# A change to a kernel

A Trainium2 kernel in raw Bass. Each change is traced through the code before it is run; then its result is given, and at the end why.

## The inputs

From the reference program:

~~~python
kernel_name = 'mk_gnn_preln_d2_gnn_r8_5acd78'
~~~

The reference program's inputs, by name, type and shape:

~~~text
x: float32 [12500, 64]
src: int32 [212500]
dst: int32 [212500]
edge_attr_16: float32 [212500, 16]
edge_type_8: int32 [212500]
L0_gnn_edge_matrix: float32 [8, 4096]
L0_gnn_w_ih: float32 [192, 64]
L0_gnn_w_hh: float32 [192, 64]
L0_gnn_b_ih: float32 [192]
L0_gnn_b_hh: float32 [192]
L1_gnn_W_att1: float32 [144, 144]
L1_gnn_b_att1: float32 [144]
L1_gnn_W_att2: float32 [1, 144]
L1_gnn_b_att2: float32 [1]
L1_gnn_W_lin: float32 [64, 64]
L1_gnn_b_lin: float32 [64]
L1_gnn_W_ih: float32 [192, 64]
L1_gnn_b_ih: float32 [192]
L1_gnn_W_hh: float32 [192, 64]
L1_gnn_b_hh: float32 [192]
~~~

## The kernel

This version passes the check below. Parts that the changes do not touch are left out, as marked.

~~~python
import concourse.bass as bass
from concourse import mybir
from contextlib import ExitStack
P = 128
N_NODES = 12500
N_EDGES = 212500
HID = 64
ATTR = 16
TYPES = 8
GATES = 3 * HID
H1 = 2 * HID + ATTR
BANK = 512
N_WIN = -(-N_NODES // P)
NW = 4 * -(-N_WIN // 4)
N_KEYS = NW
LAST_NODES = N_NODES - (N_WIN - 1) * P
COLS = 1664
SLOTS = P * COLS
TILES = SLOTS // P
LAST_COLS = N_EDGES - (P - 1) * COLS
N_PAD = SLOTS - N_EDGES
PAD_KEY = N_WIN * P
GV = 4
NS = 4
BODY = GV * NS
VISITS = BODY * -(-(-(-N_EDGES // P) + N_WIN - 1) // BODY)
LOOPS = VISITS // BODY
CS = 6
C_BODY = GV * CS
C_VISITS = C_BODY * -(-VISITS // C_BODY)
C_LOOPS = C_VISITS // C_BODY
VTAB = max(VISITS, C_VISITS)
VCHUNK = VTAB // 4
HW = N_WIN - 1
ROW_ONE = H1 + HID
ROW_SRC = ROW_ONE + 1
ROW = ROW_SRC + 1
REC0 = 2
REC1 = 3
BLOCKS = COLS // P
IDS = 4
BIG = float(1 << 20)
MASKED = float(1 << 100)
PARTS = 3
PW = PARTS * H1 // 2
EARLY = 8
PAIRS = [(a, w) for a in range(PARTS) for w in range(PARTS)][:-1]
BIAS0 = HID + GATES
BIAS = BIAS0 + HID + GATES + HID
AT_BLOCK = P // ATTR
AT_BLOCKS = TILES // AT_BLOCK
AT_LOOPS = AT_BLOCKS // 2
VGROUPS = VTAB // GV
EPS = 1.0e-5
SORT_COLS = 16
SORT_ROW = ATTR + IDS
KEPT = 128
IDX = 32
TILE_GROUPS = TILES // GV
TILE_LOOPS = TILE_GROUPS // NS
COUNT_LOOPS = N_KEYS // NS
STREAMS = 4
HALVES = 2
R_STEP = HALVES * 4 + 1
STREAM_TILES = TILES // (STREAMS * HALVES)
RANK_LOOPS = STREAM_TILES // NS
G_LOOPS = NW // 4
G_PAIRS = 10
PAIR_LOOPS = NW // 2 // G_PAIRS
H_SLOTS = 5
FIRST_W = 20
T_PAIRS = NW // 2
AT_SQRT, AT_FLAG, AT_COUNTS, AT_SORT, AT_TURN, AT_BOUND = 7, 13, 16, 19, (22, 24), (27, 30, 32)
G_GROUP = 5
N_GROUPS = NW // 2 // G_GROUP
G_DEV, G_SQ, G_VAR, G_ROOT, G_SCALE = (G_GROUP + n for n in (1, 2, 3, 4, 6))
G_LAG = 2 * G_GROUP + 3
G_RECS = 28
G_BANK = (2, 3, 7)
G_SLOTS = NW // 2 + G_LAG + 2
G_STORE = G_LAG + 5
RSQRT_BITS = 0x5f3759df
ROWS_A = 16 * ((P - 1) // 16)
class Chain:
    def __init__(self, eng, sem):
        self.eng, self.sem = eng, sem
        self.base = self.k = self.i = self.per = 0
    def body(self, i, per):
        if not self.per:
            self.base += self.k
        self.i, self.per, self.k = i, per, 0
    def end_body(self):
        assert self.k == self.per, (self.k, self.per)
        self.k = 0
    def end_loop(self, n):
        self.base += n * self.per
        self.i = self.per = self.k = 0
    def do(self, ins):
        self.k += 1
        ins.then_inc(self.sem, 1)
        return self.base + self.i * self.per + self.k
    def need(self, mark):
        self.eng.wait_ge(self.sem, mark)
    def link(self, ins):
        self.need(self.do(ins))
def first(i):
    return isinstance(i, int) and i == 0
def build(nc, x, src, dst, attr, etype, edge_matrix, w_ih0, w_hh0, b_ih0, b_hh0,
          w_att1, b_att1, w_att2, b_att2, w_lin, b_lin, w_ih1, b_ih1, w_hh1, b_hh1, out):
    f32, i32, bf16, u16 = mybir.dt.float32, mybir.dt.int32, mybir.dt.bfloat16, mybir.dt.uint16
    ALU = mybir.AluOpType
    ACT = mybir.ActivationFunctionType
    AX = mybir.AxisListType
    ENG = mybir.EngineType
    ds = bass.ds
    ctx = ExitStack()
    def sb(name, shape, dt=f32):
        return ctx.enter_context(nc.sbuf_tensor(name, shape, dt))
    def sem(name):
        return ctx.enter_context(nc.semaphore(name))
    def sems(name, n):
        return [sem(f"{name}{j}") for j in range(n)]
    def dram(name, shape, dt=f32):
        return nc.dram_tensor(name, shape, dt, kind="Internal").ap()
    def regs(engine, tab, v, top, n=GV):
        _, r = nc.values_load_multi_w_load_instructions(
            tab[0:1, ds(v, n)], engines=(engine,), min_val=0, max_val=top,
            skip_runtime_bounds_check_because="the table's entries are bounded when it is made")
        return r
    def per_group(t, a):
        return t.unsqueeze(2).to_broadcast([P, GV, a])
    with ctx:
# ... lines 133 to 153 left out
        wbase_all = sb("wbase", [P, 1 + VTAB])
        wbase = wbase_all[:, 1:1 + VTAB]
# ... lines 156 to 160 left out
        RING = 8700
# ... lines 162 to 170 left out
        AT = sb("AT", [P, TYPES * HID])
# ... lines 172 to 178 left out
        iota_b = sb("iota_b", [P, P], bf16)
# ... lines 180 to 201 left out
        before = sb("before", [P, 1], i32)
        out_of_order = sb("out_of_order", [P, 1])
        at = [0]
        def part(t, n, limit):
            at[0] += n
            assert at[0] <= limit, at[0]
            return t[:, at[0] - n:at[0]]
# ... lines 209 to 239 left out
        def groups(t, n, k, limit=RING):
            return part(t, n * GV * k, limit).rearrange("p (s u k) -> p s u k", s=n, u=GV)
        def marks(n=NS):
            return part(ring, n * GV, RING).rearrange("p (s u) -> p s u", s=n)
        def onehots(n=NS):
            return part(ring, n * GV * P // 2, RING).bitcast(bf16).rearrange("p (s u k) -> p s u k", s=n, u=GV)
        h0m = ring[:, 6780:6780 + H_SLOTS * 2 * P].rearrange("p (s u n) -> p s u n", s=H_SLOTS, u=2)
        at[0] = 0
        A_D = groups(ring, NS, P)
# ... lines 249 to 251 left out
        A_H = part(ring, 2 * HALVES * STREAMS * N_KEYS // 2, RING).bitcast(bf16).rearrange("p (b h s w) -> p b h s w", b=2, h=HALVES, s=STREAMS)
# ... lines 253 to 260 left out
        B_D = onehots()
        B_DT = groups(ring, NS, P)
# ... lines 263 to 269 left out
        C_N, C_STb = onehots(CS), onehots(CS)
        C_S = groups(ring, CS, P)
        C_W = groups(ring, 2, HID + 1)
        sel = part(ring, GV * P // 2, RING).bitcast(bf16)
        C_PT = part(ring, P, RING).bitcast(bf16).rearrange("p (s n) -> p s n", s=2)
        C_parts = part(ring, CS * PARTS * GV // 2, RING).bitcast(bf16).rearrange("p (s k) -> p s k", s=CS)
        C_kl = part(ring, CS * GV, RING).rearrange("p (s u) -> p s u", s=CS)
# ... lines 277 to 282 left out
        C_V = groups(rows_mem, CS, ROW, NW * (HID + ROW_ONE) - N_WIN * PW)
# ... lines 284 to 292 left out
        def pairs(n):
            return part(ring, 4 * n, RING).rearrange("p (s u n) -> p s u n", s=2, u=2)
# ... lines 295 to 302 left out
        banks = ctx.enter_context(nc.psum_tensor("banks", [P, 8 * BANK], f32))
        bank = [banks[:, j * BANK:(j + 1) * BANK] for j in range(8)]
        bank_b = [b.bitcast(bf16) for b in bank]
        def four(b, k):
            return b[:, 0:4 * k].rearrange("p (u k) -> p u k", u=4)
        def by_window(j):
            return banks[:, j * BANK:(j + 2) * BANK].rearrange("p (u n) -> p u n", u=2)
        def two(b, k):
            return b[:, 0:2 * k].rearrange("p (u k) -> p u k", u=2)
# ... lines 312 to 326 left out
            sem(f"d_{k}") for k in ("step", "attr", "ready", "sc", "free", "sent", "back", "ids"))
        t_st, t_keep, a_g = sems("t_st", 4), sems("t_keep", 2), sems("a_g", NS)
        b_in, b_sc, c_in = sems("b_in", NS), sems("b_sc", NS), sems("c_in", CS)
        at_in, at_st = sems("at_in", 2), sems("at_st", 2 * PARTS)
        at_T, at_cp, s_constb = sem("at_T"), sem("at_cp"), sem("s_constb")
        p_ones, p_raw, p_T, p_Tc, p_mm, p_q, p_p, p_back = (sem(f"p_{k}") for k in ("ones", "raw", "T", "Tc", "mm", "q", "p", "back"))
        p_st = sems("p_st", 2)
        t_T, t_Tc, t_mm, t_cp = (sem(f"t_{k}") for k in ("T", "Tc", "mm", "cp"))
        s_bd, s_bp = sem("s_bd"), sem("s_bp")
        n_in, s_fold, s_dev = sem("g1_in"), sem("s_fold"), sem("s_dev")
        a_D, a_mm = sem("a_D"), sem("a_mm")
        a_acc, a_zero, a_done = sem("a_acc"), sem("a_zero"), sem("a_done")
        b_D, b_pos, b_DT, b_DTc, b_hr, b_row = (sem(f"b_{k}") for k in ("D", "pos", "DT", "DTc", "hr", "row"))
        b_pad, b_padout, b_sent = sem("b_pad"), sem("b_padout"), sem("b_sent")
        c_add, c_mn, c_N, c_kl, c_S, c_St, c_STc, c_pre, c_sp, c_pt, c_pc, c_MKt, c_df, c_cr, c_mg, c_d, c_p, c_W, c_ag, c_acc = (
            sem(f"c_{k}") for k in ("add", "mn", "N", "kl", "S", "St", "STc", "pre", "sp", "pt", "pc", "MKt", "df", "cr", "mg", "d", "p", "W", "ag", "acc"))
        c_raw, c_s, c_mm = sem("c_raw"), sem("c_s"), sem("c_mm")
        kept = sem("kept")
        c_init, c_new, c_pen = sem("c_init"), sem("c_new"), sem("c_pen")
        g_T, g_Tc, g_mm, g_t, g_v, g_n, g_x = (sem(f"g0_{k}") for k in ("T", "Tc", "mm", "t", "v", "n", "x"))
        n_c = sem("g1_c")
        n_ones, s_final = sem("n_ones"), sem("s_final")
        N_CONST = 8
        N_CONSTB = 9
        N_CINIT = 8
        X_LOADS = [16, 32] + [0] * (CS - 2)
        H0_LOADS = [X_LOADS[j] + (16 * (NW // 2 // H_SLOTS) if j < H_SLOTS else 0) for j in range(CS)]
        C_LOADS = [H0_LOADS[j] + 16 * GV * C_LOOPS for j in range(CS)]
        def turn(eng, name):
            eng.sem_inc(turns[name], 1)
        em = edge_matrix.rearrange("t (m k) -> (t m) k", k=HID)
        whh1T = ring[0:HID, 3300:3300 + GATES]
        loads, turned = [], []
        def weight(pieces, n, outs):
            j = len(turned)
            t = ring[0:n, P * j:P * (j + 1)]
            for w, c in pieces:
                loads.append((t[:, c:c + w.shape[1]], w))
            end = max(c + w.shape[1] for w, c in pieces)
            turned.append((t[:, 0:end], n, end, outs))
            return t
# ... lines 368 to 383 left out
        WCOPIES = sum(len(outs) for _, _, _, outs in turned)
# ... lines 385 to 389 left out
        N_WDMA = len(loads) + len(rows_of) + 3
        N_PADDED = 5
        N_CLEAR = 9
        attrT_t = attrT_d.rearrange("(t k) p -> t k p", k=P)
        rows_t = rows_d.rearrange("(t p) k -> t p k", p=P)
        def tile_of(t, r):
            return t[ds(r, 1), :, :].rearrange("a p k -> (a p) k")
        def run_ticks(eng, tick, depth, ch=None, per=0, ns=NS, loops=LOOPS):
            def body(i, slots, alive):
                for s in slots:
                    tick(i, s, {k: ((s - k) % ns, i if s >= k else i - 1) for k in range(depth) if alive(s, k)})
            def straight(i, slots, alive):
                body(i, slots, alive)
                if ch:
                    ch.base, ch.k = ch.base + ch.k, 0
# ... lines 405 to 417 left out
        def written_out(tick, depth, n):
            for k in range(n + depth - 1):
                tick(k, {d: k - d for d in range(depth) if 0 <= k - d < n})
        def loop(eng, n, body, start=0):
            if start == 0:
                body(0)
                start = 1
            with eng.Fori(start, n) as i:
                body(i)
        def after(eng, s, t, j, back=0, slots=NS, incs=1):
            v = j * slots + (t + 1 - back)
            if not (isinstance(v, int) and v < 1):
                eng.wait_ge(s, v * incs)
        def after_c(eng, s, t, j, back=0, incs=1):
            after(eng, s, t, j, back, CS, incs)
        def after_g(eng, s, t, j, back=0, incs=1):
            after(eng, s, t, j, back, G_PAIRS, incs)
        def after2(eng, s, t, j, back=0, incs=1):
            after(eng, s, t, j, back, 2, incs)
        @block.sync
        def _(sp):
# ... lines 439 to 446 left out
            sp.dma_start(raw_lin[:, 0:1], b_lin.rearrange("(n a) -> n a", a=1), allow_slow_non_contiguous=True).then_inc(s_w, 16)
            sp.dma_start(w2bc[:, :], w_att2[0:1, :].to_broadcast([P, H1])).then_inc(s_w, 16)
            sp.dma_start(b2bc[:, :], b_att2.rearrange("(a n) -> a n", a=1).to_broadcast([P, 1])).then_inc(s_w, 16)
            sp.dma_start(xs[:, FIRST_W:N_WIN - 1, :], x[FIRST_W * P:whole, :].rearrange("(w p) f -> p w f", p=P)).then_inc(c_in[1], 16)
            sp.dma_start(xs[0:LAST_NODES, N_WIN - 1, :], x[whole:N_NODES, :]).then_inc(c_in[1], 16)
# ... lines 452 to 454 left out
            def copy_attr(done):
                sp.dma_start(attr_d[0:N_EDGES, :].rearrange("(a b) k -> a (b k)", a=500),
                             attr.rearrange("(a b) k -> a (b k)", a=500)).then_inc(done, 16)
            table_w = table.rearrange("(w p t) m -> w p (t m)", p=P, t=TYPES)
            def store_table(i):
                for s in range(2):
                    sp.wait_ge(t_Tc, 2 * i + s + 1)
                    sp.dma_start(h0T_d[:, (2 * i + s) * P:(2 * i + s + 1) * P], t_hT[0:HID, i % 2, s, :]).then_inc(t_keep[i % 2], 16)
                for s in range(2):
                    sp.wait_ge(t_cp, 2 * i + s + 1)
                    sp.dma_start(table_w[2 * i + s], t_out[i % 2][:, s, :]).then_inc(t_st[2 * (i % 2) + s], 16)
# ... lines 466 to 469 left out
            with sp.If(flag > 0):
# ... lines 471 to 474 left out
                def load_attr(i):
                    if not first(i):
                        sp.wait_ge(d_free, i)
                    sp.dma_start(d_rows[:, :, 0:ATTR], attr_p[:, ds(i * SORT_COLS, SORT_COLS), :]).then_inc(d_attr, 16)
                loop(sp, COLS // SORT_COLS, load_attr)
                sp.wait_ge(d_sent, 1)
# ... lines 481 to 497 left out
            def store_blocks(k):
                sp.wait_ge(at_cp, k + 1)
                for j in range(2):
                    for n in range(PARTS):
                        c = [m for m, pair in enumerate(PAIRS) if pair[0] == n]
                        sp.dma_start(at_dst[ds(k * 2 + j, 1), :, c[0]:c[-1] + 1, :].rearrange("b q c p -> (b q) c p"),
                                     A_atT[:, j, n, :].unsqueeze(1).to_broadcast([P, len(c), P])).then_inc(at_st[j * PARTS + n], 16)
            def load_blocks(i, k=None):
                for j in range(2):
                    if not first(i):
                        sp.wait_ge(at_sub, 2 * i - 1)
                    sp.dma_start(A_at[:, j, :].rearrange("p (t k) -> p t k", k=ATTR),
                                 at_src[ds(at_base + (i * 2 + j), 1)].rearrange("a p t k -> (a p) t k")).then_inc(at_in[j], 16)
                if k is not None:
                    store_blocks(k)
# ... lines 513 to 543 left out
            def load_attrT(i):
                for s in range(NS):
                    r = regs(ENG.SP, wfirst, i * NS + s, TILES - GV, 1)
                    if not first(i):
                        after(sp, b_hr, s, i - 1)
                    sp.dma_start(B_at[:, s, :, :], attrT_t[ds(r[0], GV), :, :].rearrange("t k p -> k t p")).then_inc(b_in[s], 16)
            for k in range(EARLY):
                loop(sp, 4 * (k + 1), load_attrT, 4 * k)
# ... lines 552 to 570 left out
            def load_rows(i):
                for s in range(CS):
                    r = regs(ENG.SP, wtile, i * C_BODY + s * GV, TILES - 1)
                    after_c(sp, c_W, s, i, CS)
                    for u in range(GV):
                        sp.dma_start(C_V[:, s, u, :], tile_of(rows_t, r[u])).then_inc(c_in[s], 16)
            loop(sp, C_LOOPS, load_rows)
            n_w = 2 * G_PAIRS
            def back(c):
                sp.dma_start(hm[0:HID, c * n_w:(c + 1) * n_w, :].rearrange("p w n -> p (w n)"), hT_d[:, c * n_w * P:(c + 1) * n_w * P]).then_inc(c_in[c], 16)
                sp.dma_start(wide[:, c * n_w * HID:(c + 1) * n_w * HID], xs_d[:, c * n_w * HID:(c + 1) * n_w * HID]).then_inc(c_in[c], 16)
            def h_back(c):
                sp.dma_start(h[:, c * n_w:(c + 1) * n_w, :].rearrange("p w k -> p (w k)"), h_d[:, c * n_w * HID:(c + 1) * n_w * HID]).then_inc(c_in[c], 16)
# ... lines 584 to 600 left out
        def _(pool):
# ... lines 602 to 624 left out
                def scatter(i):
                    pool.wait_ge(d_attr, 16 * (i + 1))
                    pool.wait_ge(d_ready, i + 1)
                    turn(pool, "pool")
                    for c in range(SORT_COLS):
                        g.indirect_dma_start(
                            out=sorted_d[:, :], out_offset=bass.IndirectOffsetOnAxis(ap=d_pos[:, c:c + 1], axis=0),
                            in_=d_rows[:, c, :], in_offset=None).then_inc(d_sc, 16)
                    pool.wait_ge(d_sc, 16 * SORT_COLS * (i + 1))
                    pool.sem_inc(d_free, 1)
# ... lines 635 to 655 left out
            for j in range(NW // 2):
# ... lines 657 to 663 left out
                ch.link(g.tensor_copy(po[0], P_raw[:, t, :, :]))
                ch.link(g.tensor_tensor(P_rest, P_raw[:, t, :, :], po[0], ALU.subtract))
                ch.link(g.tensor_copy(po[1], P_rest))
                g.tensor_tensor(po[2], P_rest, po[1], ALU.subtract).then_inc(p_p, 1)
            pool.wait_ge(b_padout, 32)
            def send(i):
                for s in range(NS):
                    after(pool, b_row, s, i, incs=2)
                    after(pool, b_pos, s, i, incs=2)
                    turn(pool, "pool")
                    for u in range(GV):
                        g.indirect_dma_start(
                            out=rows_d[:, :], out_offset=bass.IndirectOffsetOnAxis(ap=B_pos[:, s, u:u + 1], axis=0),
                            in_=B_row[:, s, u, :], in_offset=None, bounds_check=SLOTS - 1, oob_is_err=False).then_inc(b_sc[s], 16)
            loop(pool, LOOPS, send)
            for s in range(NS):
                pool.wait_ge(b_sc[s], 16 * GV * LOOPS)
            g.iota(iota_v, pattern=[[1, VTAB]], base=0, channel_multiplier=0,
                   allow_small_or_imprecise_dtypes=True).then_inc(s_iotav, 1)
            pool.sem_inc(b_sent, 1)
            pool.wait_ge(c_init, N_CINIT)
            pool.wait_ge(s_vtab, 2)
            def tick(i, s, stages):
                if 0 in stages:
                    n = i * C_BODY + s * GV
                    pool.wait_ge(c_in[s], H0_LOADS[s] + 16 * GV * (i + 1))
                    after_c(pool, c_N, s, i, CS)
                    g.tensor_tensor(C_kl[:, s, :], wbase[:, ds(n, GV)], C_V[:, s, :, ROW_SRC], ALU.subtract).then_inc(c_kl, 1)
                    m_pen = ch.do(g.tensor_tensor(C_pen[:, s, :], wbase_all[:, ds(n, GV)], wbase[:, ds(n, GV)], ALU.subtract))
                if 2 in stages:
                    t, j = stages[2]
                    sp_ = [C_parts[:, t, k * GV:(k + 1) * GV] for k in range(PARTS)]
                    after_c(pool, c_s, t, j, incs=2)
                    after_c(pool, c_pt, t, j, CS)
                    m_r = ch.do(g.tensor_tensor(C_r[:, t, :], C_s[:, t, :], sp_[0], ALU.subtract))
                if 0 in stages:
                    ch.need(m_pen)
                    g.tensor_tensor(C_pen[:, s, :], C_pen[:, s, :], C_step, ALU.mult).then_inc(c_pen, 1)
                if 2 in stages:
                    ch.need(m_r)
                    ch.link(g.tensor_tensor(sp_[1], C_r[:, t, :], C_zero, ALU.add))
                    g.tensor_tensor(sp_[2], C_r[:, t, :], sp_[1], ALU.subtract).then_inc(c_sp, 1)
                if 4 in stages:
                    t, j = stages[4]
                    after_c(pool, c_mg, t, j)
                    after_c(pool, c_p, t, j, CS)
                    ch.link(g.tensor_tensor(C_z[:, t, :], C_s[:, t, :], C_mg[:, t, :], ALU.subtract))
                    turn(pool, "pool")
                    g.tensor_scalar(C_d[:, t, :], C_z[:, t, :], 0.0, None, ALU.min).then_inc(c_d, 1)
                    after_c(pool, c_p, t, j)
                    after_c(pool, c_ag, t, j, 2)
                    g.tensor_tensor(C_W[:, t % 2, :, :], C_V[:, t, :, H1:ROW_SRC],
                                    per_group(C_p[:, t, :], HID + 1), ALU.mult).then_inc(c_W, 1)
                if 3 in stages:
                    t, j = stages[3]
                    old, new = C_mn[:, t * GV:t * GV + GV], C_mn[:, 1 + t * GV:1 + t * GV + GV]
                    mp = [C_mp[:, t, :, k] for k in range(PARTS)]
                    after_c(pool, c_new, t, j)
                    after_c(pool, c_mm, t, j, CS)
                    m_hi = ch.do(g.tensor_tensor(mp[0], new, C_zero, ALU.add))
                    m_mo = ch.do(g.tensor_tensor(C_mo[:, t, :], old, C_pen[:, t, :], ALU.add))
                    ch.need(m_hi)
                    m_r = ch.do(g.tensor_tensor(C_mr[:, t, :], new, mp[0], ALU.subtract))
                    ch.need(m_mo)
                    after_c(pool, c_cr, t, j, CS)
                    g.tensor_tensor(C_df[:, t, :], C_mo[:, t, :], new, ALU.subtract).then_inc(c_df, 1)
                    ch.need(m_r)
                    ch.link(g.tensor_tensor(mp[1], C_mr[:, t, :], C_zero, ALU.add))
                    g.tensor_tensor(mp[2], C_mr[:, t, :], mp[1], ALU.subtract).then_inc(c_mn, 1)
            run_ticks(pool, tick, 5, ch, CS * (1 + 2 + 1 + 4), CS, C_LOOPS)
            def with_features(k):
                w = slice(2 * k, 2 * k + 2)
                if k % G_PAIRS == 0:
                    pool.wait_ge(c_in[k // G_PAIRS], C_LOADS[k // G_PAIRS] + 48)
                ch.link(g.tensor_tensor(xs[:, w, :], xs[:, w, :], h[:, w, :], ALU.add))
# ... lines 739 to 749 left out
        def _(act):
# ... lines 751 to 764 left out
            def std(k, w):
                act.wait_ge(s_var, k)
                a.activation(small[:, NW + w.start:NW + w.stop], small[:, w], ACT.Sqrt, bias=eps_t[:, :], scale=1.0 / HID).then_inc(s_std, 1)
            def copy_plane(k):
                to = (src_T, idx_all)[k].rearrange("q (p j) -> q j p", j=BLOCKS)
                act.wait_ge(r_T, k + 1)
                for m in range(0, BLOCKS, 4):
                    c = min(4, BLOCKS - m)
                    last = a.copy(to[:, m:m + c, :], four(bank[4 + m // 4], P)[:, 0:c])
                last.then_inc(r_c, 1)
# ... lines 775 to 798 left out
            def pick(i):
                for q in range(KEPT // IDX):
                    if not first(i):
                        for s in range(NS):
                            act.wait_ge(a_g[s], 16 * GV * ((i - 1) * (KEPT // BODY) + (q + 1) * (IDX // BODY)))
                        turn(act, "act")
                    a.copy(A_idx[:, q * IDX:(q + 1) * IDX], idx_all[:, ds(i * KEPT + q * IDX, IDX)]).then_inc(a_idx, 1)
            loop(act, TILES // KEPT, pick)
            T = NW // 2
# ... lines 808 to 849 left out
            def rows(i, s, stages):
                if 0 in stages:
                    after(act, b_DT, s, i)
                    after(act, b_hr, s, i, NS)
                    a.copy(B_DT[:, s, :, :], four(bank_b[s % 2], P)).then_inc(b_DTc, 1)
                if 1 in stages:
                    t, j = stages[1]
                    after(act, b_hr, t, j)
                    if not first(j):
                        act.wait_ge(b_sc[t], 16 * GV * j)
                    for half in range(2):
                        a.copy(B_row[:, t, 2 * half:2 * half + 2, 0:ROW_ONE],
                               two(bank[2 + 2 * (t % 2) + half], ROW_ONE)).then_inc(b_row, 1)
            run_ticks(act, rows, 2)
            act.wait_ge(s_vtab, 2)
            act.wait_ge(c_init, N_CINIT)
            def tick(i, s, stages):
                if 0 in stages:
                    after_c(act, c_kl, s, i)
                    after_c(act, c_MKt, s, i, CS)
                    for u in range(GV):
                        last = a.activation(C_N[:, s, u, :], iota_b[:, :], ACT.Abs, bias=C_kl[:, s, u:u + 1])
                    last.then_inc(c_N, 1)
                if 2 in stages:
                    t, j = stages[2]
                    after_c(act, c_raw, t, j, incs=GV)
                    after_c(act, c_pt, t, j, CS)
                    after_c(act, c_d, t, j, CS)
                    a.activation(C_parts[:, t, 0:GV], C_raw[:, t, :], ACT.Identity, bias=b2bc[:, :]).then_inc(c_s, 1)
                    a.activation(C_s[:, t, :], C_raw[:, t, :], ACT.Identity, bias=b2bc[:, :]).then_inc(c_s, 1)
                if 0 in stages:
                    after_c(act, c_N, s, i)
                    after_c(act, c_ag, s, i, CS)
                    a.activation(C_S[:, s, :, :], C_N[:, s, :, :], ACT.Relu, bias=ones[:, 0:1], scale=-1.0).then_inc(c_S, 1)
                if 4 in stages:
                    t, j = stages[4]
                    after_c(act, c_df, t, j)
                    after_c(act, c_acc, t, j, CS)
                    a.activation(C_cr[:, t, :], C_df[:, t, :], ACT.Exp).then_inc(c_cr, 1)
                    after_c(act, c_d, t, j)
                    after_c(act, c_W, t, j, CS)
                    a.activation(C_p[:, t, :], C_d[:, t, :], ACT.Exp).then_inc(c_p, 1)
                if 0 in stages:
                    after_c(act, c_St, s, i)
                    after_c(act, c_mm, s, i, CS)
                    a.activation(C_STb[:, s, :, :], four(bank_b[0], P), ACT.Relu, bias=ones[:, 0:1], scale=-1.0).then_inc(c_STc, 1)
                if 2 in stages:
                    t, j = stages[2]
                    after_c(act, c_pt, t, j)
                    after_c(act, c_MKt, t, j, 2)
                    a.copy(C_PT[0:PARTS * GV, t % 2, :], bank_b[1][0:PARTS * GV, 0:P]).then_inc(c_pc, 1)
            run_ticks(act, tick, 5, None, 0, CS, C_LOOPS)
# ... lines 902 to 926 left out
        def _(pe):
# ... lines 928 to 936 left out
            def flag_sum():
                pe.wait_ge(s_flagp, 1)
                mm(bank[4][0:1, 3 * P:3 * P + 1], out_of_order[:, :], ones[:, 0:1], start=True, stop=True).then_inc(s_tot, 1)
            def visit_counts(k):
                pe.wait_ge(s_cnt, k + 1)
                mm(bank[4][:, 0:N_KEYS], ones[:, :], cnt[:, :], start=True, stop=True)
                mm(bank[4][:, P:P + N_KEYS], tri[:, :], cnt[:, :], start=True, stop=True)
                mm(bank[4][0:N_KEYS, 2 * P:2 * P + 1], cnt[:, :], ones[:, 0:1], start=True, stop=True).then_inc(s_tot, 1)
            def turn_plane(k):
                pe.wait_ge(s_kA, k + 1)
                if k:
                    pe.wait_ge(r_c, k)
                for j in range(BLOCKS):
                    last = tr(bank[4 + j // 4][:, (j % 4) * P:(j % 4 + 1) * P], planes[k][:, j * P:(j + 1) * P], ident[:, :])
                last.then_inc(r_T, 1)
            def bound(step):
                K = N_KEYS
# ... lines 954 to 990 left out
            def visit_tables(k):
                K = N_KEYS
# ... lines 993 to 1019 left out
            def turn_blocks(k):
                pe.wait_ge(at_sub, 2 * k + 2)
                if not first(k):
                    pe.wait_ge(at_cp, k)
                for j in range(2):
                    for n in range(PARTS):
                        m = (j * PARTS + n) * P
                        last = tr(bank_b[6][:, m:m + P], A_part[:, n, j, :], ident_b[:, :])
                last.then_inc(at_T, 1)
            def below(k, b):
                for half in range(HALVES):
                    pe.wait_ge(r_H, HALVES * k + half + 1)
                    mm(bank[4 + half][:, 0:STREAMS * N_KEYS], tri_b[:, :], A_H[:, b, half, :, :].rearrange("p s w -> p (s w)"),
                       start=False, stop=False, skip_group_check=True).then_inc(r_mm, 1)
            def rest(i, s):
                for half in range(HALVES):
                    pe.wait_ge(r_pos, R_STEP * (i - COUNT_LOOPS) + HALVES * s + half + 1)
                    mm(bank[4 + half][:, 0:STREAMS * N_KEYS], rest_b[:, :], A_H[:, s % 2, half, :, :].rearrange("p s w -> p (s w)"),
                       start=False, stop=False, skip_group_check=True).then_inc(r_mm, 1)
# ... lines 1039 to 1077 left out
            T = NW // 2
# ... lines 1079 to 1117 left out
            def rows(i, s, stages):
# ... lines 1119 to 1124 left out
                if 1 in stages:
# ... lines 1126 to 1131 left out
                    for u in range(GV):
                        b = bank[2 + 2 * (t % 2) + u // 2][:, (u % 2) * ROW_ONE:(u % 2 + 1) * ROW_ONE]
                        w = ds(r[u], 1)
                        mm(b, B_DT[:, t, u, :], qh[:, w, :].rearrange("p a k -> p (a k)"), start=True, stop=False)
                        last = mm(b[:, 0:H1], B_at[:, t, ds(o[u], 1), :].rearrange("p a k -> p (a k)"), wpair[:, :], start=False, stop=True)
                    last.then_inc(b_hr, 1)
            run_ticks(pe, rows, 2)
# ... lines 1139 to 1141 left out
            pe.wait_ge(p_back, 16 * EARLY)
            pe.wait_ge(c_init, N_CINIT)
            def tick(i, s, stages):
                if 1 in stages:
                    t1, j1 = stages[1]
                    r = regs(ENG.PE, wwin, j1 * C_BODY + t1 * GV, N_WIN - 1)
                if 4 in stages:
                    t, j = stages[4]
                    after_c(pe, c_mn, t, j)
                    after_c(pe, c_mg, t, j, 1)
                    for u in range(GV):
                        last = mm(bank[5][:, u * PARTS:(u + 1) * PARTS], C_STb[:, t, u, :], C_mp[:, t, u, :], start=True, stop=True)
                    last.then_inc(c_mm, 1)
                if 3 in stages:
                    t, j = stages[3]
                    after_c(pe, c_pc, t, j)
                    after_c(pe, c_new, t, j, 1)
                    turn(pe, "pe")
                    for u in range(GV):
                        b = bank[4][:, u * P:(u + 1) * P]
                        mm(b, C_N[:, t, u, :], big_b[:, :], start=True, stop=False)
                        last = mm(b, sel[:, u * P:(u + 1) * P], C_PT[:, t % 2, :], start=False, stop=True)
                    last.then_inc(c_MKt, 1)
                if 0 in stages:
                    after_c(pe, c_N, s, i)
                    after_c(pe, c_STc, s, i, 1)
                    for u in range(GV):
                        last = tr(bank_b[0][:, u * P:(u + 1) * P], C_N[:, s, u, :], ident_b[:, :])
                    last.then_inc(c_St, 1)
                if 1 in stages:
                    after_c(pe, c_STc, t1, j1)
                    after_c(pe, c_add, t1, j1, 1, incs=2)
                    for u in range(GV):
                        b = bank[2 + u // 2][:, (u % 2) * H1:(u % 2 + 1) * H1]
                        w = p_tab[:, ds(r[u], 1), :].rearrange("p a k -> p (a k)")
                        for k in range(PARTS):
                            last = mm(b, C_STb[:, t1, u, :], w[:, k * H1:(k + 1) * H1], start=k == 0, stop=k == PARTS - 1)
                        if u % 2:
                            last.then_inc(c_pre, 1)
                if 2 in stages:
                    t, j = stages[2]
                    after_c(pe, c_sp, t, j)
                    after_c(pe, c_pc, t, j, 1)
                    turn(pe, "pe")
                    tr(bank_b[1][0:PARTS * GV, 0:P], C_parts[:, t, :], ident_b[:, :]).then_inc(c_pt, 1)
                if 5 in stages:
                    t, j = stages[5]
                    after_c(pe, c_W, t, j)
                    after_c(pe, c_acc, t, j, 2)
                    after_c(pe, c_S, t, j)
                    for u in range(GV):
                        last = mm(bank[6 + t % 2][:, u * (HID + 1):(u + 1) * (HID + 1)], C_S[:, t, u, :], C_W[:, t % 2, u, :],
                                  start=True, stop=True)
                    last.then_inc(c_ag, 1)
# ... lines 1196 to 1220 left out
        def _(dve):
# ... lines 1222 to 1237 left out
            def per_row(t, n):
                return t.unsqueeze(2).to_broadcast([P, n, HID])
            def deviations(w, total, n):
                ch.link(v.scalar_tensor_tensor(h[:, w, :], per_row(total, n), -1.0 / HID, xs[:, w, :], ALU.mult, ALU.add))
            def scaled(w, std, n):
                ch.link(v.reciprocal(std, std))
                v.scalar_tensor_tensor(h[:, w, :], h[:, w, :], 0.0, per_row(std, n), ALU.max, ALU.mult).then_inc(s_h, 1)
            def normalise(k, w):
                n = w.stop - w.start
                flat = slice(w.start * HID, w.stop * HID)
                sq = acc_flat[:, flat].rearrange("p (w k) -> p w k", k=HID)
                var, std, mean = (small[:, j * NW + w.start:j * NW + w.stop] for j in range(3))
                ch.link(v.tensor_reduce(mean, xs[:, w, :], AX.X, ALU.add))
                deviations(w, mean, n)
                ch.link(v.tensor_tensor(sq, h[:, w, :], h[:, w, :], ALU.mult))
                v.tensor_reduce(var, sq, AX.X, ALU.add).then_inc(s_var, 1)
                dve.wait_ge(s_std, k)
                scaled(w, std, n)
# ... lines 1256 to 1260 left out
            def count(c, ids, out, w):
                c.link(v.tensor_scalar(out, ids, iota[:, ds(w, 1)], None, ALU.is_equal, ALU.add, accum_out=cnt[:, ds(w, 1)]))
            def windows(c, to, ids):
                c.link(v.tensor_scalar(scan.bitcast(i32), ids, 7, None, ALU.arith_shift_right))
                c.link(v.tensor_copy(to, scan.bitcast(i32)))
# ... lines 1266 to 1270 left out
            v.memset(ones_b[:, :], 1.0).then_inc(s_constb, 1)
            v.tensor_copy(iota_b[:, :], iota[:, :]).then_inc(s_constb, 1)
            v.tensor_copy(ident_b[:, :], ident[:, :]).then_inc(s_constb, 1)
            v.tensor_scalar(big_b[:, :], ident[:, :], -MASKED, None, ALU.mult).then_inc(s_constb, 1)
            v.tensor_copy(tri_b[:, :], tri[:, :]).then_inc(s_constb, 1)
            v.tensor_tensor(rest_b[:, :], ones[:, :], tri[:, :], ALU.subtract).then_inc(s_constb, 1)
            v.tensor_copy(diff_b[:, P - 1:P], ident[:, P - 1:P]).then_inc(s_constb, 1)
            v.tensor_tensor(diff_b[:, 0:P - 1], ident[:, 0:P - 1], ident[:, 1:P], ALU.subtract).then_inc(s_constb, 1)
            dve.wait_ge(s_fold, 1)
            v.tensor_copy(wst1[HID:P, HID:BIAS0], bank[5][HID:P, 0:GATES]).then_inc(s_constb, 1)
# ... lines 1281 to 1288 left out
            ch.link(v.tensor_copy(b_parts[:, 1, :], total))
            v.tensor_tensor(b_parts[:, 2, :], total, b_parts[:, 1, :], ALU.subtract).then_inc(w_split, 1)
            ch.link(v.tensor_copy(w_parts[:, 0, :], wattr[:, :]))
            ch.link(v.tensor_tensor(w_rest, wattr[:, :], w_parts[:, 0, :], ALU.subtract))
# ... lines 1293 to 1316 left out
            K = N_KEYS
            def totals(k):
                dve.wait_ge(s_tot, k + 2)
                if k:
                    v.tensor_copy(cc[k][0:K, :], bank[4][0:K, 2 * P:2 * P + 1]).then_inc(s_cc, 1)
                tot, incl = small[:, 3 * P:3 * P + K], small[:, 2 * P:2 * P + K]
                ch.link(v.tensor_copy(tot, bank[4][:, 0:K]))
                ch.link(v.tensor_tensor_scan(incl, tot, tot, 0.0, ALU.add, ALU.max))
                ch.link(v.tensor_tensor(incl, incl, tot, ALU.subtract))
                ch.link(v.tensor_tensor(place0[:, :], incl, bank[4][:, P:P + K], ALU.add))
            def visit_table(k):
# ... lines 1328 to 1343 left out
                ch.link(v.tensor_tensor(vend, nt[0:K, :], bank[5][0:K, 1:2], ALU.add))
                v.tensor_tensor(off[0:K, :], ft, bank[5][0:K, 1:2], ALU.subtract).then_inc(s_vcols, 1)
                dve.wait_ge(s_vsums, 4 * k + 3)
                ch.link(v.tensor_tensor(t1[0:HW], bank[5][0:HW, 2:3], off[0:HW, :], ALU.subtract))
# ... lines 1348 to 1364 left out
                    def by_group(row):
                        return row[:, c].rearrange("a (g u) -> a g u", u=GV)
# ... lines 1367 to 1379 left out
            def place(w, where, ch):
                ch.link(v.tensor_scalar(mask, win, iota[:, ds(w, 1)], None, ALU.is_equal))
                ch.link(v.tensor_tensor_scan(scan, mask, mask, place0[:, ds(w, 1)], ALU.add, ALU.max))
                turn(dve, "dve")
                ch.link(v.copy_predicated(where, mask.bitcast(u16), scan))
# ... lines 1385 to 1391 left out
                def stage(i):
                    dch.body(i, 3)
                    if not first(i):
                        dve.wait_ge(d_free, i)
                    c = ds(i * SORT_COLS, SORT_COLS)
                    for k, t in enumerate((dst_i, src_i, typ_i)):
                        dch.link(v.tensor_copy(d_rows[:, :, ATTR + k].bitcast(i32), t[:, c]))
                    v.tensor_scalar(d_pos, d_place[:, c], -1.0, None, ALU.add).then_inc(d_ready, 1)
                    dch.end_body()
# ... lines 1401 to 1431 left out
            dve.wait_ge(s_bp, 3)
            v.tensor_tensor(cc[0][0:K, :], bank[4][0:K, 0:1], b_sum[0:K, 3:4], ALU.subtract).then_inc(s_cc, 1)
            visit_table(0)
            dve.wait_ge(s_is, 2)
# ... lines 1436 to 1450 left out
            for s in range(4):
                dve.wait_ge(t_st[s], 16 * (T_PAIRS // 2))
            v.tensor_copy(seed[:, :, :], ident[:, :].rearrange("p (s n) -> p s n", s=HALVES * STREAMS)[:, :, 0:1].to_broadcast([P, HALVES * STREAMS, P])).then_inc(s_seed, 1)
            def add0(i, s):
                r = regs(ENG.DVE, wwin, i * BODY + s * GV, N_WIN - 1)
                after(dve, a_mm, s, i)
                for u in range(GV):
                    if not (first(i) and s == 0 and u == 0):
                        dve.wait_ge(a_acc, i * BODY + s * GV + u)
                    t = acc[:, ds(r[u], 1), 0:HID].rearrange("p a k -> p (a k)")
                    v.tensor_tensor(t, t, bank[s][:, u * HID:(u + 1) * HID], ALU.add).then_inc(a_acc, 1)
            def rank_onehot(i, s, half):
                dve.wait_ge(r_mm, 4 * ((i - COUNT_LOOPS) * NS + s) + 1)
                v.tensor_tensor(A_H[:, s % 2, half, :, :], iota_b[:, 0:N_KEYS].unsqueeze(1).to_broadcast([P, STREAMS, N_KEYS]),
                                A_w[:, half, :, s:s + 1].to_broadcast([P, STREAMS, N_KEYS]), ALU.is_equal).then_inc(r_H, 1)
            def rank(i, s, half):
                dve.wait_ge(r_mm, 4 * ((i - COUNT_LOOPS) * NS + s) + 5 + half)
                for j in range(STREAMS):
                    m = v.scalar_tensor_tensor(A_pick[:, half, j, :], A_H[:, s % 2, half, j, :], 1.0, bank[4 + half][:, j * N_KEYS:(j + 1) * N_KEYS],
                                               ALU.mult, ALU.mult, accum_out=A_to[:, half, j, s:s + 1])
                m.then_inc(r_pos, 1)
            def of_loop(t, i):
                return t.rearrange("p (h s k) -> p h s k", h=HALVES, s=STREAMS)[:, :, :, ds((i - COUNT_LOOPS) * NS, NS)]
            def split(k, step):
# ... lines 1475 to 1480 left out
                if step == 1:
                    ch.need(ch.base + ch.i * ch.per + ch.k)
                    v.tensor_tensor(A_rest, A_at, A_part[:, 0, :, :], ALU.subtract).then_inc(at_sub, 1)
                if step == 2:
                    dve.wait_ge(at_sub, 2 * k + 1)
                    ch.do(v.tensor_copy(A_part[:, 1, :, :], A_rest))
                if step == 3:
                    v.tensor_tensor(A_part[:, 2, :, :], A_rest, A_part[:, 1, :, :], ALU.subtract).then_inc(at_sub, 1)
            def keep_turned(k):
                dve.wait_ge(at_T, k + 1)
                if not first(k):
                    for stored in at_st:
                        dve.wait_ge(stored, 16 * k)
                v.tensor_copy(A_atT.rearrange("p j a n -> p (j a n)"), bank_b[6][:, 0:2 * PARTS * P]).then_inc(at_cp, 1)
# ... lines 1495 to 1532 left out
            R = COUNT_LOOPS + RANK_LOOPS
# ... lines 1534 to 1556 left out
            def of_group(g):
                w = slice(g * n, (g + 1) * n)
                return (w,) + tuple(small[:, j * NW + w.start:j * NW + w.stop] for j in range(3))
            def spread(g):
                w, _, _, total = of_group(g)
                dve.wait_ge(g_x, (g + 1) * G_GROUP)
                ch.link(v.tensor_reduce(total, xs[:, w, :], AX.X, ALU.add))
                if g >= 5:
                    dve.wait_ge(r_c, 2 * REC0)
                v.scalar_tensor_tensor(h2[:, w, :], per_row(total, n), -1.0 / HID, xs[:, w, :], ALU.mult, ALU.add).then_inc(s_dev, 1)
# ... lines 1567 to 1586 left out
            T = NW // 2
# ... lines 1588 to 1630 left out
            dve.wait_ge(b_pad, 2)
            v.memset(padrows[:, :, ROW_SRC], float(PAD_KEY)).then_inc(b_pad, 1)
            dve.wait_ge(s_constb, N_CONSTB)
            def rows(i):
                ch.body(i, (3 + GV) * NS)
                for s in range(NS):
# ... lines 1637 to 1647 left out
                    if not first(i):
                        dve.wait_ge(b_sc[s], 16 * GV * i)
                    v.tensor_copy(B_row[:, s, :, ROW_SRC], B_rec[:, s, :, 0]).then_inc(b_pos, 1)
                    v.tensor_scalar(B_pos[:, s, :], B_sh[:, s, :], BIG, None, ALU.add).then_inc(b_pos, 1)
                ch.end_body()
# ... lines 1653 to 1658 left out
            visit_table(1)
            v.memset(acc[:, :, :], 0.0).then_inc(c_init, 1)
            v.memset(sel, 0.0).then_inc(c_init, 1)
            dve.wait_ge(c_init, 2)
            v.tensor_copy(sel[0:PARTS * GV, :].rearrange("p (u n) -> p u n", u=GV),
                          sel_a[:, :].unsqueeze(2).to_broadcast([PARTS * GV, GV, P])).then_inc(c_init, 1)
            v.memset(C_PT, 0.0).then_inc(c_init, 1)
            v.memset(wbase_all[:, 0:1], -float(P)).then_inc(c_init, 1)
            v.memset(C_mn[:, 0:1], 0.0).then_inc(c_init, 1)
            v.memset(C_zero, 0.0).then_inc(c_init, 1)
            v.memset(C_step, MASKED / P).then_inc(c_init, 1)
            dve.wait_ge(c_init, N_CINIT)
            def tick(i, s, stages):
                def add_sums(u):
                    k = acc[:, ds(r[u], 1), :].rearrange("p a k -> p (a k)")
                    return v.scalar_tensor_tensor(k, k, C_cr[:, t6, u:u + 1], bank[6 + t6 % 2][:, u * (HID + 1):(u + 1) * (HID + 1)],
                                                  ALU.mult, ALU.add)
                def score(u):
                    v.scalar_tensor_tensor(C_V[:, t1, u, 0:H1], C_V[:, t1, u, 0:H1], 0.0, w2bc[:, :], ALU.max, ALU.mult,
                                           accum_out=C_raw[:, t1, u:u + 1]).then_inc(c_raw, 1)
                def add_parts(half):
                    c = slice(2 * half, 2 * half + 2)
                    v.tensor_tensor(C_V[:, t1, c, 0:H1], two(bank[2 + half], H1), C_V[:, t1, c, 0:H1], ALU.add).then_inc(c_add, 1)
                if 6 in stages:
                    t6, j6 = stages[6]
                    r = regs(ENG.DVE, wwin, j6 * C_BODY + t6 * GV, N_WIN - 1)
                    after_c(dve, c_ag, t6, j6)
                    after_c(dve, c_cr, t6, j6)
                    after_c(dve, c_acc, t6, j6, 1)
                    m_acc = ch.do(add_sums(0))
                if 4 in stages:
                    t4, j4 = stages[4]
                    after_c(dve, c_mm, t4, j4)
                    after_c(dve, c_d, t4, j4, CS)
                    v.tensor_reduce(C_mg[:, t4, :], bank[5][:, 0:GV * PARTS].rearrange("p (u k) -> p u k", k=PARTS), AX.X, ALU.add).then_inc(c_mg, 1)
                if 6 in stages:
                    ch.need(m_acc)
                    m_acc = ch.do(add_sums(1))
                if 3 in stages:
                    t3, j3 = stages[3]
                    after_c(dve, c_MKt, t3, j3)
                    m_tm = ch.do(v.tensor_reduce(C_tm[:, t3, :], four(bank[4], P), AX.X, ALU.max))
                if 6 in stages:
                    ch.need(m_acc)
                    m_acc = ch.do(add_sums(2))
                if 3 in stages:
                    k = t3 * GV
                    ch.need(m_tm)
                    after_c(dve, c_pen, t3, j3)
                    after_c(dve, c_new, t3, j3, 1)
                    after_c(dve, c_mn, t3, j3, CS - 1)
                    v.tensor_tensor_scan(C_mn[:, 1 + k:1 + k + GV], C_pen[:, t3, :], C_tm[:, t3, :], C_mn[:, k:k + 1],
                                         ALU.add, ALU.max).then_inc(c_new, 1)
                if 6 in stages:
                    ch.need(m_acc)
# ... lines 1714 to 1739 left out
            def update1(k, stages):
# ... lines 1741 to 1745 left out
                if 1 in stages:
# ... lines 1747 to 1755 left out
                    if j % G_PAIRS == 0:
                        dve.wait_ge(c_in[j // G_PAIRS], C_LOADS[j // G_PAIRS] + 48)
                    v.tensor_tensor(e, d, h[:, w, :], ALU.subtract).then_inc(g_x, 1)
            written_out(update1, 2, NW // 2)
_INS = ['x', 'src', 'dst', 'edge_attr_16', 'edge_type_8', 'L0_gnn_edge_matrix', 'L0_gnn_w_ih', 'L0_gnn_w_hh',
        'L0_gnn_b_ih', 'L0_gnn_b_hh', 'L1_gnn_W_att1', 'L1_gnn_b_att1', 'L1_gnn_W_att2', 'L1_gnn_b_att2',
        'L1_gnn_W_lin', 'L1_gnn_b_lin', 'L1_gnn_W_ih', 'L1_gnn_b_ih', 'L1_gnn_W_hh', 'L1_gnn_b_hh']
_OUTS = [((12500, 64), 'float32')]
def kernel(**inputs):
# ... lines 1765 to 1770 left out
    for name in _INS:
        a = _np.ascontiguousarray(inputs[name])
        arrays[f"in_{name}_dram"] = a
        args.append(nc.dram_tensor(f"in_{name}_dram", a.shape, _mybir.dt.from_np(a.dtype), kind="ExternalInput").ap())
    for i, (shape, dtype) in enumerate(_OUTS):
        dt = _mybir.dt.from_np(_np.dtype(dtype))
        args.append(nc.dram_tensor(f"out_{i}_dram", shape, dt, kind="ExternalOutput").ap())
# ... lines 1778 to 1781 left out
~~~

## The check

Each version is built for the chip and then run in the instruction-level simulator with its race detector on. The run must end, and the outputs must be finite and agree with the reference within bounds. A version can fail by a data race, a semaphore race, a deadlock, NaN or inf, wrong values, a read of memory that it has not written, or a refusal by the build. The simulator fills memory that was never written with NaN and refuses most reads of bytes that still belong to an earlier tile.

## Change 1, to the kernel above

~~~diff
--- before.py
+++ after.py
@@ -44,6 +44,7 @@
 PARTS = 3
 PW = PARTS * H1 // 2
 EARLY = 8
+BY_ACT = 2
 PAIRS = [(a, w) for a in range(PARTS) for w in range(PARTS)][:-1]
 BIAS0 = HID + GATES
 BIAS = BIAS0 + HID + GATES + HID
@@ -342,7 +343,7 @@
             sem(f"c_{k}") for k in ("add", "mn", "N", "kl", "S", "St", "STc", "pre", "sp", "pt", "pc", "MKt", "df", "cr", "mg", "d", "p", "W", "ag", "acc"))
         c_raw, c_s, c_mm = sem("c_raw"), sem("c_s"), sem("c_mm")
         kept = sem("kept")
-        c_init, c_new, c_pen = sem("c_init"), sem("c_new"), sem("c_pen")
+        c_init, c_new, c_pen, c_A = sem("c_init"), sem("c_new"), sem("c_pen"), sem("c_abs")
         g_T, g_Tc, g_mm, g_t, g_v, g_n, g_x = (sem(f"g0_{k}") for k in ("T", "Tc", "mm", "t", "v", "n", "x"))
         n_c = sem("g1_c")
         n_ones, s_final = sem("n_ones"), sem("s_final")
@@ -688,7 +689,9 @@
                     n = i * C_BODY + s * GV
                     pool.wait_ge(c_in[s], H0_LOADS[s] + 16 * GV * (i + 1))
                     after_c(pool, c_N, s, i, CS)
-                    g.tensor_tensor(C_kl[:, s, :], wbase[:, ds(n, GV)], C_V[:, s, :, ROW_SRC], ALU.subtract).then_inc(c_kl, 1)
+                    after_c(pool, c_A, s, i, CS)
+                    g.tensor_tensor(C_kl[:, s, 0:BY_ACT], wbase[:, ds(n, BY_ACT)], C_V[:, s, 0:BY_ACT, ROW_SRC], ALU.subtract).then_inc(c_kl, 1)
+                    g.tensor_tensor(C_kl[:, s, BY_ACT:GV], C_V[:, s, BY_ACT:GV, ROW_SRC], wbase[:, ds(n + BY_ACT, GV - BY_ACT)], ALU.subtract).then_inc(c_kl, 1)
                     m_pen = ch.do(g.tensor_tensor(C_pen[:, s, :], wbase_all[:, ds(n, GV)], wbase[:, ds(n, GV)], ALU.subtract))
                 if 2 in stages:
                     t, j = stages[2]
@@ -865,11 +868,11 @@
             act.wait_ge(c_init, N_CINIT)
             def tick(i, s, stages):
                 if 0 in stages:
-                    after_c(act, c_kl, s, i)
+                    after_c(act, c_kl, s, i, incs=2)
                     after_c(act, c_MKt, s, i, CS)
-                    for u in range(GV):
+                    for u in range(BY_ACT):
                         last = a.activation(C_N[:, s, u, :], iota_b[:, :], ACT.Abs, bias=C_kl[:, s, u:u + 1])
-                    last.then_inc(c_N, 1)
+                    last.then_inc(c_A, 1)
                 if 2 in stages:
                     t, j = stages[2]
                     after_c(act, c_raw, t, j, incs=GV)
@@ -879,6 +882,7 @@
                     a.activation(C_s[:, t, :], C_raw[:, t, :], ACT.Identity, bias=b2bc[:, :]).then_inc(c_s, 1)
                 if 0 in stages:
                     after_c(act, c_N, s, i)
+                    after_c(act, c_A, s, i)
                     after_c(act, c_ag, s, i, CS)
                     a.activation(C_S[:, s, :, :], C_N[:, s, :, :], ACT.Relu, bias=ones[:, 0:1], scale=-1.0).then_inc(c_S, 1)
                 if 4 in stages:
@@ -1164,6 +1168,7 @@
                     last.then_inc(c_MKt, 1)
                 if 0 in stages:
                     after_c(pe, c_N, s, i)
+                    after_c(pe, c_A, s, i)
                     after_c(pe, c_STc, s, i, 1)
                     for u in range(GV):
                         last = tr(bank_b[0][:, u * P:(u + 1) * P], C_N[:, s, u, :], ident_b[:, :])
@@ -1679,6 +1684,13 @@
                 def add_parts(half):
                     c = slice(2 * half, 2 * half + 2)
                     v.tensor_tensor(C_V[:, t1, c, 0:H1], two(bank[2 + half], H1), C_V[:, t1, c, 0:H1], ALU.add).then_inc(c_add, 1)
+                if 0 in stages:
+                    after_c(dve, c_kl, s, i, incs=2)
+                    after_c(dve, c_MKt, s, i, CS)
+                    after_c(dve, c_S, s, i, CS)
+                    n = GV - BY_ACT
+                    v.tensor_tensor(C_N[:, s, BY_ACT:GV, :], iota_b[:, :].unsqueeze(1).to_broadcast([P, n, P]),
+                                    C_kl[:, s, BY_ACT:GV].unsqueeze(2).to_broadcast([P, n, P]), ALU.not_equal).then_inc(c_N, 1)
                 if 6 in stages:
                     t6, j6 = stages[6]
                     r = regs(ENG.DVE, wwin, j6 * C_BODY + t6 * GV, N_WIN - 1)
~~~

### Trace

1. Hunks in order.
 - `BY_ACT = 2`, a constant.
 - New semaphore `c_A`, named `c_abs`.
 - Pool stage 0: an extra wait on `c_A`. `C_kl` is now written by two subtracts, [0:2] as wbase minus source and [2:4] as source minus wbase. `c_kl` rises by 2 per tick.
 - ACT stage 0: waits `c_kl` with incs=2, runs Abs on u=0,1 only and increments `c_A`.
 - ACT `C_S`: an extra wait on `c_A`.
 - PE stage 0 transpose: an extra wait on `c_A`.
 - DVE stage 0, new: waits on `c_kl`, `c_MKt` and `c_S`, then a `not_equal` into `C_N[:, s, 2:4, :]` and an increment of `c_N`.

2. Values. Does the DVE half mean the same as the Abs half? Abs gives |iota + wbase - src|, zero exactly where iota = src - wbase. The DVE half compares `iota_b` with src - wbase and gives 0 there, 1 elsewhere. `C_S` and `C_STb` are Relu(1 - N), so distances 1, 2, 50 and plain 1 all become 0. Operands are integers: 0..127 is exact in bf16, and sources below 12672 are exact in fp32, the precision the Vector engine computes in. A pad key outside the window gives 1 in every column, hence a zero one-hot, as before.

3. The third use of `C_N` is `mm(b, C_N[:, t, u, :], big_b[:, :], ...)`, giving -MASKED·N. Could weaker masking spoil the running maximum? With N = 1 the mask is -2^100, already the smallest mask for a neighbouring node. A real score stays far above it. For an absent node, the first visit has wbase_all[0] = -128 and wbase[0] = 0, so pen = -128·2^100/128 = -2^100 and state = max(0 - 2^100, -2^100) = -2^100. At the next window, state is max(-2^101, -2^100) = -2^100. `C_cr` = exp(-2^101 + 2^100) = 0. When the node first gets an edge in the same window, mo = -2^100 and new = score, so exp gives 0 and the accumulator starts correctly. The three-part split of -2^100 is exact in its first part, with remainders 0, and its products with zero one-hot entries stay finite. The mixture of Abs and `not_equal` groups in one scan is harmless, since both have masks of at most -2^100.

4. Operands. The two Pool subtracts use SBUF only. `wbase[:, ds(n + BY_ACT, GV - BY_ACT)]`: C_VISITS = 24·74 = 1776, the last n is 1772, so 1774..1775 are within VTAB ≥ 1776. The DVE inputs are both shaped [P, 2, 128] by broadcast and the output is [P, 2, 128] bf16 in SBUF. `rank_onehot` uses the same form with a comparison. Both SBUF inputs start at partition 0, so no quadrant condition of the Vector page is met. `iota_b` was written with `s_constb`, and DVE waits `s_constb, N_CONSTB` before phase B.

5. `c_kl` counts. Tick 0: Pool raises 1, 2; ACT and DVE wait 2. Tick 7 (i=1, s=1): Pool raises to 16; waits are (6+2)·2 = 16. Last tick, number 443: 888. Could 16 be reached with tick 7's second subtract missing? That would need an increment of tick 8, issued later on the same Pool queue; each core works through its instructions in order and an instruction completes only when all eight have, so the later one cannot complete first. `c_A` and `c_N` each rise by 1 per tick from one engine each, so every printed wait keeps its count.

6. WAR on `C_kl`: tick 6 overwrites slot 0. Readers are now ACT for [0:2] and DVE for [2:4]. Pool waits `c_N` ≥ 1 and `c_A` ≥ 1, closing both.

7. WAR on `C_N` slot 0 at tick 6. Readers of tile 0 are ACT (`C_S`), the PE transpose and the PE mask matmul. DVE waits `c_S` ≥ 1 and `c_MKt` ≥ 1. The transpose of tile 0 sits before that matmul on PE; the Trainium skill's TensorE page has matmuls completing in program order, so `c_MKt` covers it. ACT's own half has the `c_MKt` wait, and that wait covers its `C_S` read too: PE waited `c_STc`, which ACT raises after `C_S`, before that matmul.

8. RAW on `C_N`. ACT's Relu waits `c_N` and `c_A`; the PE transpose waits both. The PE stage 3 matmul comes three ticks later on the same queue, behind those waits. Both halves are covered.

9. First write of `C_N` by DVE: its ring bytes served phase B. Is DVE ordered after the old users? DVE waits `c_kl` ≥ 2; Pool raised that after waiting for every `b_sc`. Those scatters followed `b_row` (ACT copies), which followed `b_hr` (PE reads of `B_DT` and `B_at`). Pool also waited `s_vtab` 2 and `c_init`. The chain reaches DVE through the semaphore. The table code in the left-out parts is not guessed at.

10. Deadlock. DVE now blocks at the head of tick T on kl(T). Pool reaches kl(T) after its tick T-1, which needs mg(T-5) and new(T-4), both from DVE tick T-1, and p(T-5) from ACT tick T-1. ACT tick T-1 needs N(T-1) from the head of DVE tick T-1 and raw(T-3) from DVE tick T-2. DVE tick T-1 needs mm(T-5) and MKt(T-4) from PE tick T-1 before its transpose; these need mn(T-5) from Pool tick T-2, and pc(T-4) from ACT tick T-2. PE then takes N(T-1), ready at that head. Nothing in tick T-1 needs DVE tick T.
 Within tick T: N(T) needs kl(T), from Pool's head of tick T, and MKt(T-6) and S(T-6), both old. Pool's wait p(T-4) needs ACT past `C_S`(T), which needs N(T), which needs only kl(T), already issued at Pool's head. The row load for T needs W(T-6). No cycle. Tick 0: the back waits vanish, N(0) follows kl(0).

11. Chain bookkeeping. The new DVE operation uses `then_inc(c_N)` and not `ch.do`, so the per-body count asserted by `end_body` is unchanged. Pool's two subtracts also bypass `ch`; its `CS * (1 + 2 + 1 + 4)` stands. In the drain, stage 0 is not alive on any engine by the same `run_ticks` rule; part of `run_ticks` is left out, as is the end of the DVE tick. The local `n` is assigned only in the stage 0 branch; the printed lines of that tick do not read it otherwise.

12. One semaphore more: the printed list is short of the 256 on the core, of which some are reserved, and the hidden ones are few lines. No SBUF is added.

13. Weighing: no step met a fault. The riskiest access is the DVE write of `C_N[:, s, BY_ACT:GV, :]` over bytes that ACT and PE still read; `after_c(dve, c_MKt, s, i, CS)` with `after_c(dve, c_S, s, i, CS)` closes it. The forecast is that the check is passed, with some doubt left to the unprinted lines.

Verdict before the run: it passes the check (chance of passing: 88 in 100).

### Result

The version passed the check. It also gave the right result on a Trainium2 chip.

## Why change 1 passed

A near version failed with a semaphore race:

~~~text
SemaphoreRace: Activation (I-6891) waits for semaphore $218 c_N >= 2, which can be met by DVE (I-19348) (incremented it to 1), Activation (I-6889) (incremented it to 2) and also by DVE (I-19348) (incremented it to 1), DVE (I-19350) (incremented it to 3): on hardware the wait may pass after either.
~~~

From that version to this one:

~~~diff
--- before.py
+++ after.py
@@ -344,5 +344,5 @@
         c_raw, c_s, c_mm = sem("c_raw"), sem("c_s"), sem("c_mm")
         kept = sem("kept")
-        c_init, c_new, c_pen = sem("c_init"), sem("c_new"), sem("c_pen")
+        c_init, c_new, c_pen, c_A = sem("c_init"), sem("c_new"), sem("c_pen"), sem("c_abs")
         g_T, g_Tc, g_mm, g_t, g_v, g_n, g_x = (sem(f"g0_{k}") for k in ("T", "Tc", "mm", "t", "v", "n", "x"))
         n_c = sem("g1_c")
@@ -689,5 +689,6 @@
                     n = i * C_BODY + s * GV
                     pool.wait_ge(c_in[s], H0_LOADS[s] + 16 * GV * (i + 1))
-                    after_c(pool, c_N, s, i, CS, incs=2)
+                    after_c(pool, c_N, s, i, CS)
+                    after_c(pool, c_A, s, i, CS)
                     g.tensor_tensor(C_kl[:, s, 0:BY_ACT], wbase[:, ds(n, BY_ACT)], C_V[:, s, 0:BY_ACT, ROW_SRC], ALU.subtract).then_inc(c_kl, 1)
                     g.tensor_tensor(C_kl[:, s, BY_ACT:GV], C_V[:, s, BY_ACT:GV, ROW_SRC], wbase[:, ds(n + BY_ACT, GV - BY_ACT)], ALU.subtract).then_inc(c_kl, 1)
@@ -872,5 +873,5 @@
                     for u in range(BY_ACT):
                         last = a.activation(C_N[:, s, u, :], iota_b[:, :], ACT.Abs, bias=C_kl[:, s, u:u + 1])
-                    last.then_inc(c_N, 1)
+                    last.then_inc(c_A, 1)
                 if 2 in stages:
                     t, j = stages[2]
@@ -881,5 +882,6 @@
                     a.activation(C_s[:, t, :], C_raw[:, t, :], ACT.Identity, bias=b2bc[:, :]).then_inc(c_s, 1)
                 if 0 in stages:
-                    after_c(act, c_N, s, i, incs=2)
+                    after_c(act, c_N, s, i)
+                    after_c(act, c_A, s, i)
                     after_c(act, c_ag, s, i, CS)
                     a.activation(C_S[:, s, :, :], C_N[:, s, :, :], ACT.Relu, bias=ones[:, 0:1], scale=-1.0).then_inc(c_S, 1)
@@ -1166,5 +1168,6 @@
                     last.then_inc(c_MKt, 1)
                 if 0 in stages:
-                    after_c(pe, c_N, s, i, incs=2)
+                    after_c(pe, c_N, s, i)
+                    after_c(pe, c_A, s, i)
                     after_c(pe, c_STc, s, i, 1)
                     for u in range(GV):
~~~

The Vector engine and ScalarE now each write half of `C_N`, and nothing orders one half against the other. The easiest break is a count fed by both. The passing version counts each half apart: `last.then_inc(c_A, 1)` for the two Abs tiles, and `c_N` from the `not_equal` alone. ACT, PE and Pool then use `after_c(..., c_N, ...)` together with `after_c(..., c_A, ...)`.

The near version put both on `c_N` and waited with `incs=2`. DVE's tile 1 `not_equal` needs only `c_kl` ≥ 4 at its start (its back waits vanish), not ACT's tile 0 Abs. So `c_N` can reach 2 by DVE I-19348 plus ACT I-6889, or by DVE I-19348 plus DVE I-19350, as the message says. In the second case the wait of I-6891, likely the one before the `C_S` Relu, no longer vouches for the Abs half. PE's transpose wait had the same form, and Pool's wait before rewriting `C_kl` too; no message names them.

The deciding rule comes from the message: a wait must not be satisfiable by an increment it did not count, one that is ordered neither after the wait nor after the increments it counted. `c_kl` still rises twice per tick, but both increments come from Pool in queue order. Overwriting is held off by DVE's waits on `c_MKt` and `c_S`.

The trace in hindsight. The forecast was right. Step 5 decided it: "`c_A` and `c_N` each rise by 1 per tick from one engine each", which is exactly what the near version lacked; steps 6 and 8 place both waits before the readers and the rewrite. Recounted: `C_VISITS` 1776, last n 1772, 444 ticks, `c_kl` 888 at the end and 16 at tick 7.

Step 12 rested on a guess about hidden semaphores. The message numbers `c_N` $218, and 35 are allocated after it in the passing version, so the margin to 256 is likely small if numbering is contiguous; the build's acceptance settles it. Steps 9, 10 and 11 leaned partly on left-out lines; the passing run supports them for the simulator, and the right result on the chip agrees.

To carry over. When work that fed one semaphore is split between two engines, check that no wait's total can be reached by one engine running a tick ahead; here a semaphore per producer, both waited on by every consumer, kept the count tied to both halves.
